# A change to a kernel

A Trainium2 kernel in raw Bass. Each change is traced through the code before it is run; then its result is given, and at the end why.

## The inputs

From the reference program:

~~~python
kernel_name = 'mk_gnn_preln_d1_gnn_r32_f0fe2a'
~~~

The reference program's inputs, by name, type and shape:

~~~text
x: float32 [50000, 160]
src: int32 [25000]
dst: int32 [25000]
edge_attr_32: float32 [25000, 32]
node_vec1: float32 [50000, 1]
L0_gnn_W1: float32 [64, 8, 64]
L0_gnn_W2: float32 [32, 8, 64]
L0_gnn_W3: float32 [64, 8, 32]
L0_gnn_W4: float32 [32, 8, 32]
L0_gnn_Wm: float32 [160, 160]
L0_gnn_bm: float32 [160]
L0_gnn_Wu: float32 [320, 160]
L0_gnn_bu: float32 [160]
~~~

## The kernel

This version passes the check below.

~~~python
import numpy as np
import concourse.bass as bass
from concourse import mybir
from contextlib import ExitStack
N_NODES, N_EDGES = 50000, 25000
D, DE = 160, 32
MUL0, MUL1, MB = 64, 32, 8
P = 128
EPS = 1e-5
RPP = 8
GROUP = P * RPP
NG = -(-N_NODES // GROUP)
TAIL_ROWS = N_NODES - (NG - 1) * GROUP
TAIL_P = TAIL_ROWS // RPP
TAIL_A = TAIL_P // 16 * 16
XS = 4
TPC = 4
CHUNK = TPC * P
NC = -(-N_EDGES // CHUNK)
E_PAD = NC * CHUNK
OUT_ROWS = N_NODES + P
C_S1 = 1.0 / np.sqrt(2.0) / np.sqrt(MUL0 * MB)
C_S2 = 1.0 / np.sqrt(2.0) / (np.sqrt(3.0) * np.sqrt(MUL1 * MB))
C_V1 = 1.0 / np.sqrt(2.0) / np.sqrt(MUL0 * MB)
C_V2 = 1.0 / np.sqrt(2.0) / np.sqrt(MUL1 * MB)
def gnn_program(nc, x, dst_cols, src_cols, src_rows, attr_t, w1, w2, w3, w4, wm_bm_t, wu_top_blocks,
                wu_bot, bu, eye, delta, places, spare, out):
    f32, i32 = mybir.dt.float32, mybir.dt.int32
    ALU, ACT = mybir.AluOpType, mybir.ActivationFunctionType
    ctx = ExitStack()
    def sb(name, shape, dt=f32):
        return ctx.enter_context(nc.sbuf_tensor(name, shape, dt))
    def sem(name):
        return ctx.enter_context(nc.semaphore(name))
    with ctx:
        bank = [ctx.enter_context(nc.psum_tensor(f"bank{i}", [P, 512], f32)) for i in range(8)]
        ident = sb("ident", [P, P])
        deltas = sb("deltas", [P, MUL1])
        place = sb("place", [P, TPC + 1])
        spare_row = sb("spare_row", [P, 1])
        w1_raw, w1_sb = sb("w1_raw", [P, 4, MUL0]), sb("w1_sb", [P, 4, MUL0])
        w2_raw, w2_sb = sb("w2_raw", [P, 2, MUL0]), sb("w2_sb", [P, 2, MUL0])
        w3_raw, w3_sb = sb("w3_raw", [P, 2, P]), sb("w3_sb", [P, 2, P])
        w4_raw, w4_sb = sb("w4_raw", [P, 2, MUL1]), sb("w4_sb", [P, 2, MUL1])
        wmT_a, wmT_b = sb("wmT_a", [P, D + 1]), sb("wmT_b", [D - P, D + 1])
        wub_a, wub_b = sb("wub_a", [P, D]), sb("wub_b", [D - P, D])
        wc_s, wc_v = sb("wc_s", [P, D]), sb("wc_v", [3 * MUL1 + 1, D])
        wut = sb("wut", [P, 8, D])
        bu_all = sb("bu_all", [P, D])
        eps_ap, one = sb("eps_ap", [P, 1]), sb("one", [P, 1])
        x_sb = sb("x_sb", [P, XS, RPP, D])
        y_sb = sb("y_sb", [P, 2, RPP, D])
        xb = sb("xb", [P, 2, RPP, D])
        hn = sb("hn", [P, 2, 2, 4 * D])
        hT = sb("hT", [P, 2, 5 * P])
        bst = sb("bst", [P, RPP, 6])
        mv = sb("mv", [P, RPP, 2])
        std = sb("std", [P, RPP])
        r0, r1, r2 = sb("r0", [P, RPP]), sb("r1", [P, RPP]), sb("r2", [P, RPP])
        rstd = sb("rstd", [P, 2, RPP])
        nbias = sb("nbias", [P, 2, RPP])
        node_ln = (r0, r1, r2, rstd, nbias)
        dst_sb = sb("dst_sb", [P, 2, TPC], i32)
        src_sb = sb("src_sb", [P, 2, TPC], i32)
        src_f = sb("src_f", [P, 2, TPC])
        src_row = sb("src_row", [P, 2, CHUNK], i32)
        attr = sb("attr", [P, 2, 8, CHUNK])
        xg = sb("xg", [P, 2, TPC, D])
        e_bst, e_mv, e_std = sb("e_bst", [P, TPC, 6]), sb("e_mv", [P, TPC, 2]), sb("e_std", [P, TPC])
        e_rstd, e_nbias = sb("e_rstd", [P, 2, TPC]), sb("e_nbias", [P, 2, TPC])
        edge_ln = (sb("e_r0", [P, TPC]), sb("e_r1", [P, TPC]), sb("e_r2", [P, TPC]), e_rstd, e_nbias)
        hg = sb("hg", [P, 2, TPC, 5, 4, 32])
        xsT = sb("xsT", [P, CHUNK])
        xv2 = sb("xv2", [P, CHUNK])
        p_xs = sb("p_xs", [P, 2, 2, CHUNK])
        p_v2 = sb("p_v2", [P, 3, 2, CHUNK])
        p_d = sb("p_d", [P, 3, 2, CHUNK])
        p_y = sb("p_y", [P, 2, 3, CHUNK])
        equal = sb("equal", [P, 2, TPC, P])
        to_spare, neg_src = sb("to_spare", [P, 2, TPC]), sb("neg_src", [P, TPC])
        apart = sb("apart", [P, TPC, P])
        shift = sb("shift", [P, 2, TPC])
        row_i = sb("row_i", [P, 2, TPC], i32)
        tp_s = sb("tp_s", [P, CHUNK])
        tp_v = sb("tp_v", [3 * MUL1 + 1, CHUNK])
        raw_msg = sb("raw_msg", [P, TPC, D + 1])
        msg = sb("msg", [P, 2, TPC, D + 1])
        zero_rows = sb("zero_rows", [P, D])
        w_in, w_in2 = sem("w_in"), sem("w_in2")
        wut_ready, bu_in, xb_ready = sem("wut_ready"), sem("bu_in"), sem("xb_ready")
        w_ready = sem("w_ready")
        wc_mm = sem("wc_mm")
        x_in = [sem(f"x_in{s}") for s in range(XS)]
        y_out = [sem(f"y_out{s}") for s in range(2)]
        stats_done, mv_ready, std_ready = sem("stats_done"), sem("mv_ready"), sem("std_ready")
        rstd_step, norm_ready = sem("rstd_step"), sem("norm_ready")
        h_ready, hT_full, hT_ready, out_full, y_ready = (
            sem(n) for n in ("h_ready", "hT_full", "hT_ready", "out_full", "y_ready"))
        prep = sem("prep")
        dst_in = [sem(f"dst_in{s}") for s in range(2)]
        src_in = [sem(f"src_in{s}") for s in range(2)]
        attr_in = [sem(f"attr_in{s}") for s in range(2)]
        xg_in = [sem(f"xg_in{s}") for s in range(2)]
        g_stats, g_mv, g_std, g_step, g_norm, g_h = (
            sem(n) for n in ("g_stats", "g_mv", "g_std", "g_step", "g_norm", "g_h"))
        front_full, taken = sem("front_full"), sem("taken")
        s_full, v_full, raw_full, msg_full = (sem(n) for n in ("s_full", "v_full", "raw_full", "msg_full"))
        xsT_ready, xv2_ready, s_ready, v_ready, raw_ready, msg_ready = (
            sem(n) for n in ("xsT_ready", "xv2_ready", "s_ready", "v_ready", "raw_ready", "msg_ready"))
        d_ready, pool_d1, pool_d = sem("d_ready"), sem("pool_d1"), sem("pool_d")
        eq_ready, eq_step, place_ready = sem("eq_ready"), sem("eq_step"), sem("place_ready")
        row_step, row_ready = sem("row_step"), sem("row_ready")
        spare_in = sem("spare_in")
        added = sem("added")
        msg_free = sem("msg_free")
        passed_dve, passed_pool = sem("passed_dve"), sem("passed_pool")
        block = ctx.enter_context(nc.Block())
        def bcast(ap, shape):
            return ap.broadcast_to(shape)
        def hg_block(s, t, n):
            return hg[:, s, t, n].rearrange("p b a -> p (b a)")
        def rows_of(dram, g):
            return dram[bass.ds(g * GROUP, GROUP), :].rearrange("(p r) d -> p r d", r=RPP)
        TB = (NG - 1) * GROUP
        def tail_of(dram, p0, p1):
            return dram[TB + p0 * RPP:TB + p1 * RPP, :].rearrange("(p r) d -> p r d", r=RPP)
        def newton(eng, ns, var, mean, s, std, ln, std_sem, value, step, step0, done):
            r0, r1, r2, rstd, nbias = ln
            eng.wait_ge(std_sem, value)
            nc.vector.reciprocal(r0[:], std[:]).then_inc(step, 1)
            eng.wait_ge(step, step0 + 1)
            ns.scalar_tensor_tensor(r1[:], var, EPS, r0[:], ALU.add, ALU.mult).then_inc(step, 1)
            eng.wait_ge(step, step0 + 2)
            ns.scalar_tensor_tensor(r2[:], r1[:], -0.5, r0[:], ALU.mult, ALU.mult).then_inc(step, 1)
            eng.wait_ge(step, step0 + 3)
            ns.scalar_tensor_tensor(rstd[:, s], r2[:], 1.5, r0[:], ALU.add, ALU.mult).then_inc(step, 1)
            eng.wait_ge(step, step0 + 4)
            ns.scalar_tensor_tensor(nbias[:, s], mean, -1.0, rstd[:, s], ALU.mult, ALU.mult).then_inc(done, 1)
        N_W, N_W2 = 2, 11
        @block.sync
        def _(sp):
            node_loads = [(ident[:], eye), (wut[:], wu_top_blocks)]
            edge_loads = [
                (deltas[:], delta), (place[:], places), (spare_row[:], spare),
                (w1_raw[:], w1), (w2_raw[:], w2), (w3_raw[:], w3), (w4_raw[:], w4),
                (wmT_a[:], wm_bm_t[0:P, :]), (wmT_b[:], wm_bm_t[P:D, :]),
                (wub_a[:], wu_bot[0:P, :]), (wub_b[:], wu_bot[P:D, :]),
            ]
            assert len(node_loads) == N_W and len(edge_loads) == N_W2
            sp.dma_start(x_sb[:, 0], rows_of(x, 0)).then_inc(x_in[0], 16)
            sp.dma_start(bu_all[:], bu.partition_broadcast(P)).then_inc(bu_in, 16)
            for dst, src in node_loads:
                sp.dma_start(dst, src).then_inc(w_in, 16)
            for g in range(1, XS):
                sp.dma_start(x_sb[:, g], rows_of(x, g)).then_inc(x_in[g], 16)
            for dst, src in edge_loads:
                sp.dma_start(dst, src).then_inc(w_in2, 16)
            def edge_load(c, j, gathered=None, reused=True):
                s, z = j % 2, (j + 1) % 2
                if gathered is not None:
                    sp.wait_ge(xg_in[z], gathered)
                    sp.dma_start(dst_sb[:, z], dst_cols[c + 1]).then_inc(dst_in[z], 16)
                if reused:
                    sp.wait_ge(eq_ready, c - 1)
                sp.dma_start(src_sb[:, s], src_cols[c]).then_inc(src_in[s], 16)
                sp.dma_start(src_row[:, s], src_rows[c].partition_broadcast(P)).then_inc(src_in[s], 16)
                if reused:
                    sp.wait_ge(taken, 6 * (c - 1))
                    sp.wait_ge(pool_d, c - 1)
                for b in range(4):
                    if reused:
                        sp.wait_ge(*((taken, 6 * c - 5), (g_norm, c + 1), (d_ready, 2 * c - 1), (d_ready, 2 * c))[b])
                    sp.dma_start(attr[32 * b:32 * b + 32, s], attr_t[c, b].partition_broadcast(32)).then_inc(attr_in[s], 16)
            for c in range(2):
                sp.dma_start(dst_sb[:, c], dst_cols[c]).then_inc(dst_in[c], 16)
            edge_load(0, 0, reused=False)
            def store(g, j):
                sp.wait_ge(y_ready, (g + 1) * 4)
                sp.dma_start(rows_of(out, g), y_sb[:, j % 2]).then_inc(y_out[j % 2], 16)
            def load(g, j):
                sp.dma_start(x_sb[:, j % XS], rows_of(x, g)).then_inc(x_in[j % XS], 16)
            with sp.Fori(0, (NG - 5) // XS) as q:
                for j in range(XS):
                    store(q * XS + j, j)
                    load(q * XS + j + XS, j)
            for g in range(NG - 5, NG - 1):
                store(g, g)
                if g + XS == NG - 1:
                    sp.dma_start(x_sb[0:TAIL_A, g % XS], tail_of(x, 0, TAIL_A)).then_inc(x_in[g % XS], 16)
                    sp.dma_start(x_sb[TAIL_A:TAIL_P, g % XS], tail_of(x, TAIL_A, TAIL_P)).then_inc(x_in[g % XS], 16)
            sp.wait_ge(y_ready, NG * 4)
            s = (NG - 1) % 2
            sp.dma_start(tail_of(out, 0, TAIL_A), y_sb[0:TAIL_A, s]).then_inc(y_out[s], 16)
            sp.dma_start(tail_of(out, TAIL_A, TAIL_P), y_sb[TAIL_A:TAIL_P, s]).then_inc(y_out[s], 16)
            edge_load(1, 1, 64, reused=False)
            with sp.Fori(0, (NC - 3) // 2) as m:
                edge_load(2 * m + 2, 2, 64 * m + 64)
                edge_load(2 * m + 3, 3, 64 * m + 128)
            edge_load(NC - 1, NC - 1)
            sp.wait_ge(added, 16 * (1 + TPC * NC))
        @block.tensor
        def _(pe):
            pe.wait_ge(w_in, 16 * N_W)
            def transpose_half(n, s, half):
                pe.wait_ge(h_ready, n + 1)
                for b in range(5):
                    o = bank[half][:, b * P:b * P + P] if b < 4 else bank[2 + half][:, 0:P]
                    last = nc.tensor.transpose(o, hn[:, s, half, b * P:b * P + P], ident[:])
                last.then_inc(hT_full, 1)
            def update_half(n, half, first=False):
                pe.wait_ge(hT_ready, n + 1)
                for t in range(2):
                    if not first:
                        pe.wait_ge(y_ready, 2 * n + t - 3)
                    o = bank[4 + 2 * half + t]
                    for pair in range(2):
                        r = 2 * pair + t
                        for u in range(2):
                            last = nc.tensor.matmul(
                                o[:, pair * D:pair * D + D], hT[:, half, (r + u) * P:(r + u) * P + P], wut[:, 2 * r + u],
                                start=(pair == 0 and u == 0), stop=(pair == 1 and u == 1), skip_group_check=True)
                    last.then_inc(out_full, 1)
            def node_group(g, j):
                transpose_half(2 * g, j % 2, 0)
                update_half(2 * g - 1, 1)
                transpose_half(2 * g + 1, j % 2, 1)
                update_half(2 * g, 0)
            transpose_half(0, 0, 0)
            transpose_half(1, 0, 1)
            pe.wait_ge(wut_ready, 1)
            update_half(0, 0, first=True)
            transpose_half(2, 1, 0)
            update_half(1, 1, first=True)
            transpose_half(3, 1, 1)
            update_half(2, 0)
            with pe.Fori(0, (NG - 3) // 2) as q:
                node_group(2 * q + 2, 2)
                node_group(2 * q + 3, 3)
            node_group(NG - 1, NG - 1)
            update_half(2 * NG - 1, 1)
            def front_x(s, pos, n):
                for t in range(TPC):
                    last = nc.tensor.transpose(bank[pos][:, t * P:t * P + P], hg_block(s, t, n), ident[:])
                last.then_inc(front_full, 1)
            def front_y(pos, j):
                nc.tensor.matmul(bank[pos][:], w3_sb[:, j, :], xsT[:], start=True, stop=True).then_inc(front_full, 1)
            def scalars(w, n, p, first=False, last=False):
                for j in range(2):
                    mm = nc.tensor.matmul(bank[4][MUL0 * j:MUL0 * j + MUL0, :], w[:, n(j), :], p[:, j, :],
                                          start=first, stop=last)
                if last:
                    mm.then_inc(s_full, 1)
            def vectors(w, p, first=False, last=False):
                for i in range(3):
                    mm = nc.tensor.matmul(bank[5][MUL1 * i:MUL1 * i + MUL1, :], w, p(i), start=first, stop=last)
                return mm
            def messages(half):
                for u in range(2):
                    t = 2 * half + u
                    nc.tensor.matmul(bank[6][:, u * D:u * D + D], tp_s[:, t * P:t * P + P], wc_s[:],
                                     start=(u == 0), stop=False, skip_group_check=True)
                    mm = nc.tensor.matmul(bank[6][:, u * D:u * D + D], tp_v[:, t * P:t * P + P], wc_v[:],
                                          start=False, stop=(u == 1), skip_group_check=True)
                mm.then_inc(raw_full, 1)
            def merge(half, z):
                for u in range(2):
                    t = 2 * half + u
                    mm = nc.tensor.matmul(bank[7][:, u * (D + 1):(u + 1) * (D + 1)], equal[:, z, t, :], raw_msg[:, t, :],
                                          start=(u == 0), stop=(u == 1), skip_group_check=True)
                mm.then_inc(msg_full, 1)
            def combine_weights():
                for rows, o, p0 in ((slice(0, MUL0), bank[6], 0), (slice(0, MUL0), bank[6], MUL0),
                                    (slice(MUL0, D + 1), bank[7], 0)):
                    p1 = p0 + rows.stop - rows.start
                    nc.tensor.matmul(o[p0:p1, 0:D], wmT_a[:, rows], wub_a[:], start=True, stop=False)
                    nc.tensor.matmul(o[p0:p1, 0:D], wmT_b[:, rows], wub_b[:], start=False, stop=True).then_inc(wc_mm, 1)
            def edge_chunk(k, j, front=True, back=True):
                s, z = j % 2, (j + 1) % 2
                if front:
                    pe.wait_ge(g_h, k + 1)
                    if back:
                        pe.wait_ge(xv2_ready, k)
                    front_x(s, 0, 0)
                    if back:
                        pe.wait_ge(taken, 6 * k - 1)
                    front_x(s, 1, 1)
                    front_x(s, 3, 3)
                    if back:
                        pe.wait_ge(taken, 6 * k)
                    front_x(s, 2, 2)
                if back:
                    pe.wait_ge(pool_d1, k)
                    scalars(w2_sb, lambda j: j, p_d[:, 2], last=True)
                if not back:
                    pe.wait_ge(y_ready, 4 * NG)
                    pe.wait_ge(w_ready, 4)
                if back:
                    pe.wait_ge(taken, 6 * k)
                    pe.wait_ge(pool_d, k)
                    pe.wait_ge(v_ready, k)
                    vectors(deltas[:], lambda i: p_y[:, 0, i], first=True)
                    vectors(deltas[:], lambda i: p_y[:, 1, i])
                    vectors(w4_sb[:, 0, :], lambda i: p_v2[:, i, 0])
                    vectors(w4_sb[:, 1, :], lambda i: p_v2[:, i, 1], last=True).then_inc(v_full, 1)
                if front:
                    pe.wait_ge(taken, 6 * k + 1)
                    pe.wait_ge(s_ready, k + 1)
                    scalars(w1_sb, lambda j: j, p_xs[:, 0], first=True)
                    pe.wait_ge(taken, 6 * k + 2)
                    scalars(w1_sb, lambda j: 2 + j, p_xs[:, 1])
                    pe.wait_ge(xsT_ready, 2 * k + 1)
                    front_x(s, 0, 4)
                if back:
                    if not front or isinstance(k, int):
                        pe.wait_ge(place_ready, 1)
                        pe.wait_ge(w_ready, 7)
                    pe.wait_ge(s_ready, k + 1)
                    pe.wait_ge(v_ready, k + 1)
                    pe.wait_ge(raw_ready, 2 * k)
                    messages(0)
                if front:
                    pe.wait_ge(xsT_ready, 2 * k + 2)
                    front_y(1, 0)
                if back:
                    pe.wait_ge(eq_ready, k)
                    pe.wait_ge(raw_ready, 2 * k + 1)
                    pe.wait_ge(msg_ready, 2 * k)
                    merge(0, z)
                    messages(1)
                if not back:
                    combine_weights()
                if front:
                    pe.wait_ge(taken, 6 * k + 4)
                    front_y(2, 1)
                    pe.wait_ge(d_ready, 2 * k + 2)
                    scalars(w2_sb, lambda j: j, p_d[:, 0])
                if back:
                    pe.wait_ge(raw_ready, 2 * k + 2)
                    pe.wait_ge(msg_ready, 2 * k + 1)
                    merge(1, z)
            edge_chunk(0, 0, back=False)
            edge_chunk(1, 1)
            with pe.Fori(0, (NC - 3) // 2) as m:
                edge_chunk(2 * m + 2, 2)
                edge_chunk(2 * m + 3, 3)
            edge_chunk(NC - 1, NC - 1)
            edge_chunk(NC, NC, front=False)
        @block.scalar
        def _(act):
            def node_sqrt(g):
                act.wait_ge(mv_ready, g + 1)
                nc.scalar.activation(std[:], mv[:, :, 1], ACT.Sqrt, bias=eps_ap[:]).then_inc(std_ready, 1)
            def node_norm(g, j, half):
                s = j % 2
                act.wait_ge(norm_ready, g + 1)
                for t in range(4 * half, 4 * half + 4):
                    at = D * (t % 4)
                    last = nc.scalar.activation(hn[:, s, half, at:at + D], x_sb[:, j % XS, t], ACT.Relu,
                                                bias=nbias[:, s, t:t + 1], scale=rstd[:, s, t:t + 1])
                last.then_inc(h_ready, 1)
            def node_evac(n, half):
                act.wait_ge(hT_full, n + 1)
                nc.scalar.activation(hT[:, half, 0:4 * P], bank[half][:], ACT.Copy)
                nc.scalar.activation(hT[:, half, 4 * P:5 * P], bank[2 + half][:, 0:P], ACT.Copy).then_inc(hT_ready, 1)
            def node_group(g, j, norm_next=True, sqrt_next=True):
                node_norm(g, j, 1)
                node_evac(2 * g, 0)
                if norm_next:
                    node_norm(g + 1, j + 1, 0)
                node_evac(2 * g + 1, 1)
                if sqrt_next:
                    node_sqrt(g + 2)
            act.wait_ge(prep, 1)
            nc.scalar.activation(e_std[:, 0:1], eps_ap[:], ACT.Sqrt)
            node_sqrt(0)
            node_norm(0, 0, 0)
            node_sqrt(1)
            node_group(0, 0)
            act.wait_ge(w_in2, 16 * N_W2)
            nc.scalar.activation(w1_sb[:], w1_raw[:], ACT.Copy, scale=float(C_S1)).then_inc(w_ready, 1)
            nc.scalar.activation(w2_sb[:], w2_raw[:], ACT.Copy, scale=float(C_S2)).then_inc(w_ready, 1)
            nc.scalar.activation(w3_sb[:], w3_raw[:], ACT.Copy, scale=float(C_V1)).then_inc(w_ready, 1)
            nc.scalar.activation(w4_sb[:], w4_raw[:], ACT.Copy, scale=float(C_V2)).then_inc(w_ready, 1)
            with act.Fori(0, (NG - 5) // 4) as q:
                for j in range(1, 5):
                    node_group(4 * q + j, j)
            for g in range(NG - 4, NG - 1):
                node_group(g, g, sqrt_next=g + 2 < NG)
            def edge_sqrt(c):
                act.wait_ge(g_mv, c + 1)
                nc.scalar.activation(e_std[:], e_mv[:, :, 1], ACT.Sqrt, bias=eps_ap[:]).then_inc(g_std, 1)
            def edge_norm(c, j, tiles, free=True):
                s = j % 2
                if tiles[0] == 0:
                    act.wait_ge(g_norm, c + 1)
                    if free:
                        act.wait_ge(front_full, 7 * c - 9)
                for t in tiles:
                    norm = dict(bias=e_nbias[:, s, t:t + 1], scale=e_rstd[:, s, t:t + 1])
                    sc = xg[:, s, t, 0:MUL0].rearrange("p (n a) -> p n a", n=2)
                    vc = xg[:, s, t, MUL0:D].rearrange("p (a i) -> p i a", i=3)
                    nc.scalar.activation(hg[:, s, t, 0:2], sc.unsqueeze(2).broadcast_to([P, 2, 4, 32]), ACT.Relu, **norm)
                    last = nc.scalar.activation(hg[:, s, t, 2:5], vc.unsqueeze(2).broadcast_to([P, 3, 4, 32]), ACT.Relu, **norm)
                if t == TPC - 1:
                    last.then_inc(g_h, 1)
            def equality(k, j, arrived):
                s = j % 2
                act.wait_ge(src_in[s], 2 * arrived)
                if not (isinstance(k, int) and k < 2):
                    act.wait_ge(row_ready, k - 1)
                nc.scalar.activation(src_f[:, s], src_sb[:, s], ACT.Copy)
                nc.scalar.activation(to_spare[:, s], src_sb[:, s], ACT.Identity, scale=-1.0, bias=spare_row[:])
                nc.scalar.activation(neg_src[:], src_sb[:, s], ACT.Copy, scale=-1.0).then_inc(eq_step, 1)
                act.wait_ge(eq_step, 2 * k + 1)
                for t in range(TPC):
                    last = nc.scalar.activation(apart[:, t], src_row[:, s, t * P:t * P + P], ACT.Square, bias=neg_src[:, t:t + 1])
                last.then_inc(eq_step, 1)
            def equality_end(k, j):
                s = j % 2
                act.wait_ge(eq_step, 2 * k + 2)
                nc.scalar.activation(equal[:, s], apart[:], ACT.Relu, scale=-1.0, bias=one[:]).then_inc(eq_ready, 1)
            def raw_out(k, half):
                act.wait_ge(raw_full, 2 * k - 1 + half)
                nc.scalar.activation(raw_msg[:, 2 * half:2 * half + 2, 0:D],
                                     bank[6][:, 0:2 * D].rearrange("p (t d) -> p t d", t=2),
                                     ACT.Copy).then_inc(raw_ready, 1)
            def msg_out(k, z, half):
                act.wait_ge(msg_full, 2 * k - 1 + half)
                if half == 0:
                    act.wait_ge(msg_free, k)
                nc.scalar.activation(
                    msg[:, z, 2 * half:2 * half + 2],
                    bank[7][:, 0:2 * (D + 1)].rearrange("p (t d) -> p t d", t=2),
                    ACT.Copy).then_inc(msg_ready, 1)
            def edge_chunk(k, j, arrived, front=True, back=True, ahead=True):
                s, z = j % 2, (j + 1) % 2
                if front:
                    for h in range(2):
                        act.wait_ge(front_full, 7 * k + 1 + h)
                        nc.scalar.activation(xsT[32 * h:32 * h + 32], bank[h][32 * h:32 * h + 32, :],
                                             ACT.Copy).then_inc(xsT_ready, 1)
                if back:
                    act.wait_ge(s_full, k)
                    nc.scalar.activation(tp_s[:], bank[4][:], ACT.Copy).then_inc(s_ready, 1)
                if front:
                    equality(k, j, arrived)
                if ahead:
                    edge_sqrt(k + 1)
                if front:
                    equality_end(k, j)
                if back:
                    act.wait_ge(v_full, k)
                    nc.scalar.activation(tp_v[0:3 * MUL1], bank[5][0:3 * MUL1, :], ACT.Copy).then_inc(v_ready, 1)
                if ahead:
                    edge_norm(k + 1, j + 1, [0], free=back)
                if front:
                    act.wait_ge(front_full, 7 * k + 5)
                    if back:
                        act.wait_ge(pool_d, k)
                    nc.scalar.activation(xv2[:], bank[0][:], ACT.Copy).then_inc(xv2_ready, 1)
                if back:
                    raw_out(k, 0)
                if ahead:
                    edge_norm(k + 1, j + 1, [1, 2], free=back)
                if back:
                    msg_out(k, z, 0)
                    raw_out(k, 1)
                if ahead:
                    edge_norm(k + 1, j + 1, [3], free=back)
                if back:
                    msg_out(k, z, 1)
                else:
                    act.wait_ge(wc_mm, 3)
                    nc.scalar.activation(wc_s[0:MUL0], bank[6][0:MUL0, 0:D], ACT.Copy).then_inc(w_ready, 1)
                    nc.scalar.activation(wc_s[MUL0:P], bank[6][MUL0:P, 0:D], ACT.Copy).then_inc(w_ready, 1)
                    nc.scalar.activation(wc_v[:], bank[7][0:3 * MUL1 + 1, 0:D], ACT.Copy).then_inc(w_ready, 1)
            act.sem_inc(s_ready, 1)
            act.sem_inc(v_ready, 1)
            act.sem_inc(raw_ready, 2)
            act.sem_inc(msg_ready, 2)
            edge_sqrt(0)
            node_group(NG - 1, NG - 1, norm_next=False, sqrt_next=False)
            edge_norm(0, 0, range(TPC), free=False)
            edge_chunk(0, 0, 16, back=False)
            edge_chunk(1, 1, 16)
            with act.Fori(0, (NC - 5) // 2) as m:
                edge_chunk(2 * m + 2, 2, 16 * m + 32)
                edge_chunk(2 * m + 3, 3, 16 * m + 32)
            edge_chunk(NC - 3, NC - 3, 16 * (NC // 2))
            edge_chunk(NC - 2, NC - 2, 16 * (NC // 2))
            edge_chunk(NC - 1, NC - 1, 16 * (NC // 2) + 16, ahead=False)
            edge_chunk(NC, NC, 0, front=False, ahead=False)
        @block.vector
        def _(dve):
            nc.vector.memset(eps_ap[:], EPS)
            nc.vector.memset(one[:], 1.0)
            nc.vector.memset(tp_v[3 * MUL1:3 * MUL1 + 1, :], 1.0)
            nc.vector.memset(xsT[MUL0:P, :], 0.0)
            nc.vector.memset(zero_rows[:], 0.0).then_inc(prep, 1)
            def add_identity():
                dve.wait_ge(w_in, 16 * N_W)
                for r in range(4):
                    ranges = [(32 * r, P)] if r != 1 else [(32, 64), (64, P)]
                    for a, b in ranges:
                        nc.vector.tensor_tensor(wut[a:b, 2 * r, a - 32 * r:b - 32 * r], wut[a:b, 2 * r, a - 32 * r:b - 32 * r],
                                                ident[a:b, a:b], ALU.add)
                    b, c0 = 32 * r + 32, P - 32 * r
                    last = nc.vector.tensor_tensor(wut[0:b, 2 * r + 1, c0:c0 + b], wut[0:b, 2 * r + 1, c0:c0 + b],
                                                   ident[0:b, 0:b], ALU.add)
                last.then_inc(wut_ready, 1)
            def node_stats(g, j, arrived):
                s = j % 2
                dve.wait_ge(x_in[j % XS], arrived)
                for t in range(RPP):
                    last = nc.vector.bn_stats(bst[:, t], x_sb[:, j % XS, t])
                last.then_inc(stats_done, 1)
                dve.wait_ge(stats_done, g + 1)
                dve.sem_inc(passed_dve, 1)
                for t in range(RPP):
                    last = nc.vector.bn_aggr(mv[:, t], bst[:, t])
                last.then_inc(mv_ready, 1)
            def node_newton(g, j):
                newton(dve, nc.vector, mv[:, :, 1], mv[:, :, 0], j % 2, std, node_ln, std_ready, g + 1,
                       rstd_step, 4 * g, norm_ready)
            def node_add(g, j, half, y_free=None):
                s = j % 2
                if half == 0:
                    dve.wait_ge(xb_ready, g + 1)
                if y_free is not None and half == 0:
                    dve.wait_ge(y_out[s], y_free)
                for b in range(2 * half, 2 * half + 2):
                    dve.wait_ge(out_full, 4 * g + b + 1)
                    r0_, r1_ = 4 * (b // 2) + b % 2, 4 * (b // 2) + 4
                    nc.vector.tensor_tensor(
                        y_sb[:, s, r0_:r1_:2], bank[4 + b][:, 0:2 * D].rearrange("p (t d) -> p t d", t=2),
                        xb[:, s, r0_:r1_:2], ALU.add).then_inc(y_ready, 1)
            def node_group(g, j, arrived=None, y_free=None):
                if arrived is not None:
                    node_stats(g + 2, j + 2, arrived)
                node_add(g, j, 0, y_free)
                if arrived is not None:
                    node_newton(g + 2, j + 2)
                node_add(g, j, 1)
            def edge_stats(c, j, arrived):
                dve.wait_ge(xg_in[j % 2], arrived)
                for t in range(TPC):
                    last = nc.vector.bn_stats(e_bst[:, t], xg[:, j % 2, t])
                last.then_inc(g_stats, 1)
                dve.wait_ge(g_stats, c + 1)
                dve.sem_inc(passed_dve, 1)
                for t in range(TPC):
                    last = nc.vector.bn_aggr(e_mv[:, t], e_bst[:, t])
                last.then_inc(g_mv, 1)
            def edge_newton(c, j):
                newton(dve, nc.vector, e_mv[:, :, 1], e_mv[:, :, 0], j % 2, e_std, edge_ln, g_std, c + 1,
                       g_step, 4 * c, g_norm)
            node_stats(0, 0, 16)
            node_newton(0, 0)
            node_stats(1, 1, 16)
            node_newton(1, 1)
            add_identity()
            for g in range(2):
                node_group(g, g, 16)
            with dve.Fori(0, (NG - 5) // 4) as q:
                for j in range(2, 6):
                    node_group(4 * q + j, j, 16 * q + 16 * ((j + 2) // XS) + 16, 32 * q + 16 * (j // 2))
            for g in range(NG - 3, NG):
                last = g + 2 == NG - 1
                node_group(g, g, 16 * ((g + 2) // XS + 1) + 16 if last else None, 16 * (g // 2))
                if last:
                    edge_stats(0, 0, 64)
                if g == NG - 2:
                    edge_newton(0, 0)
            def times(o, pos, a):
                n = a.shape[1]
                return nc.vector.tensor_tensor(o, bank[pos][:].unsqueeze(1).broadcast_to([P, n, CHUNK]), a, ALU.mult)
            def rows(c, j):
                s = j % 2
                dve.wait_ge(msg_ready, 2 * c + 4)
                nc.vector.scalar_tensor_tensor(shift[:, s], msg[:, s, :, D], place[:, TPC:TPC + 1], to_spare[:, s],
                                               ALU.is_gt, ALU.mult).then_inc(row_step, 1)
                dve.wait_ge(row_step, c + 1)
                nc.vector.tensor_tensor(row_i[:, s], shift[:, s], src_f[:, s], ALU.add).then_inc(row_ready, 1)
            def edge_chunk(k, j, arrived, arrived2, prev=True, ahead=True):
                s = j % 2
                if not (isinstance(k, int) and k < 2):
                    rows(k - 2, j)
                dve.wait_ge(attr_in[s], 4 * arrived)
                for h in range(2):
                    dve.wait_ge(xsT_ready, 2 * k + 1 + h)
                    times(p_xs[:, h], h, attr[:, s, 0:2]).then_inc(taken, 1)
                    if ahead and h == 0:
                        edge_stats(k + 1, j + 1, arrived2)
                if ahead:
                    edge_newton(k + 1, j + 1)
                for n, i in enumerate((1, 0)):
                    dve.wait_ge(front_full, 7 * k + 3 + n)
                    product = times(p_d[:, i], 2 + i, attr[:, s, 2 + 2 * i:4 + 2 * i])
                    if n == 1:
                        product.then_inc(d_ready, 1)
                    if prev and n == 0:
                        dve.wait_ge(v_full, k)
                    times(p_v2[:, i], 2 + i, attr[:, s, 0:2]).then_inc(taken, 1)
                dve.wait_ge(d_ready, 2 * k + 1)
                nc.vector.tensor_tensor(p_d[:, 0], p_d[:, 0], p_d[:, 1], ALU.add).then_inc(d_ready, 1)
                for u in range(2):
                    dve.wait_ge(front_full, 7 * k + 6 + u)
                    times(p_y[:, u], 1 + u, attr[:, s, 2 + u:8:2]).then_inc(taken, 1)
            dve.wait_ge(w_in2, 16 * N_W2)
            nc.vector.tensor_copy(raw_msg[:, :, D], place[:, 0:TPC]).then_inc(place_ready, 1)
            edge_chunk(0, 0, 16, 64, prev=False)
            edge_chunk(1, 1, 16, 128)
            with dve.Fori(0, (NC - 5) // 2) as m:
                edge_chunk(2 * m + 2, 2, 16 * m + 32, 64 * m + 128)
                edge_chunk(2 * m + 3, 3, 16 * m + 32, 64 * m + 192)
            n = NC // 2
            edge_chunk(NC - 3, NC - 3, 16 * n, 64 * n)
            edge_chunk(NC - 2, NC - 2, 16 * n, 64 * n + 64)
            edge_chunk(NC - 1, NC - 1, 16 * n + 16, 0, ahead=False)
            rows(NC - 2, NC - 2)
            rows(NC - 1, NC - 1)
        @block.gpsimd
        def _(pool):
            pool.wait_ge(prep, 1)
            pool.sem_inc(msg_free, 2)
            pool.dma_start(out[N_NODES:OUT_ROWS, :], zero_rows[:]).then_inc(added, 16)
            def gather(s, t):
                nc.gpsimd.indirect_dma_start(
                    out=xg[:, s, t], out_offset=None, in_=x,
                    in_offset=bass.IndirectOffsetOnAxis(ap=dst_sb[:, s, t:t + 1], axis=0)).then_inc(xg_in[s], 16)
            def scatter(k2, s, t):
                if t == 0:
                    pool.wait_ge(row_ready, k2 + 1)
                pool.wait_ge(added, 64 * k2 + 16 * t + 16)
                pool.sem_inc(passed_pool, 1)
                nc.gpsimd.indirect_dma_start(
                    out=out, out_offset=bass.IndirectOffsetOnAxis(ap=row_i[:, s, t:t + 1], axis=0),
                    in_=msg[:, s, t, 0:D], in_offset=None, compute_op=ALU.add).then_inc(added, 16)
            def product(o, s, n, done):
                nc.gpsimd.tensor_tensor(o, xv2[:].unsqueeze(1).broadcast_to([P, 2, CHUNK]),
                                        attr[:, s, n:n + 2], ALU.mult).then_inc(done, 1)
            def edge_chunk(k, j, arrived, arrived_attr, gathers=True, products=True, scatters=True):
                s = j % 2
                first = isinstance(k, int) and k == 0
                if scatters:
                    scatter(k - 2, s, 0)
                if gathers:
                    pool.wait_ge(dst_in[s], arrived)
                    pool.wait_ge(g_h, k + 1)
                    pool.sem_inc(passed_pool, 1)
                    gather(s, 0)
                    gather(s, 1)
                if scatters:
                    scatter(k - 2, s, 1)
                if gathers:
                    gather(s, 2)
                    gather(s, 3)
                if scatters:
                    scatter(k - 2, s, 2)
                if products:
                    pool.wait_ge(attr_in[s], arrived_attr)
                    pool.wait_ge(xv2_ready, k + 1)
                    product(p_d[:, 2], s, 6, pool_d1)
                if scatters:
                    scatter(k - 2, s, 3)
                if products:
                    if not first:
                        pool.wait_ge(v_full, k)
                    product(p_v2[:, 2], s, 0, pool_d)
                if scatters:
                    pool.wait_ge(added, 64 * k - 48)
                    pool.sem_inc(msg_free, 1)
            def add_bias(g, j, arrived, reused=True):
                pool.wait_ge(x_in[j % XS], arrived)
                if reused:
                    pool.wait_ge(y_ready, 4 * (g - 1))
                nc.gpsimd.tensor_tensor(xb[:, j % 2], x_sb[:, j % XS], bu_all[:].unsqueeze(1).broadcast_to([P, RPP, D]),
                                        ALU.add).then_inc(xb_ready, 1)
            pool.wait_ge(bu_in, 16)
            for g in range(2):
                add_bias(g, g, 16, reused=False)
            for s in range(2):
                pool.wait_ge(dst_in[s], 16)
                pool.sem_inc(passed_pool, 1)
                for t in range(TPC):
                    gather(s, t)
            with pool.Fori(0, (NG - 5) // 4) as q:
                for j in range(2, 6):
                    add_bias(4 * q + j, j, 16 * q + 16 * (j // XS) + 16)
            for g in range(NG - 3, NG):
                add_bias(g, g, 16 * (g // XS) + (32 if g == NG - 1 else 16))
            edge_chunk(0, 0, 32, 64, scatters=False)
            edge_chunk(1, 1, 32, 64, scatters=False)
            pool.wait_ge(y_out[0], 16 * ((NG + 1) // 2) + 16)
            pool.wait_ge(y_out[1], 16 * (NG // 2))
            with pool.Fori(0, (NC - 5) // 2) as m:
                edge_chunk(2 * m + 2, 2, 16 * m + 48, 64 * m + 128)
                edge_chunk(2 * m + 3, 3, 16 * m + 48, 64 * m + 128)
            edge_chunk(NC - 3, NC - 3, 16 * (NC // 2) + 16, 64 * (NC // 2))
            edge_chunk(NC - 2, NC - 2, 0, 64 * (NC // 2), gathers=False)
            edge_chunk(NC - 1, NC - 1, 0, 64 * (NC // 2) + 64, gathers=False)
            edge_chunk(NC, NC, 0, 0, gathers=False, products=False)
            edge_chunk(NC + 1, NC + 1, 0, 0, gathers=False, products=False)
def kernel(**inputs):
    import numpy as _np
    import concourse.bacc as _bacc
    from concourse import mybir as _mybir
    from concourse.bass_utils import run_bass_kernel_spmd as _run
    get = lambda n: _np.ascontiguousarray(inputs[n])
    pad = E_PAD - N_EDGES
    dst = _np.concatenate([get("dst"), _np.zeros(pad, _np.int32)])
    src = _np.concatenate([get("src"), (N_NODES + _np.arange(N_EDGES, E_PAD) % P).astype(_np.int32)])
    attr = _np.concatenate([get("edge_attr_32"), _np.zeros((pad, DE), _np.float32)])
    order = _np.array([[MB * kind and (MB + 3 * b + kind - 1) or b for kind in range(4) for b in (4 * 0 + b4, 4 + b4)]
                       for b4 in range(4)])
    attr_t = attr[:, order.ravel()].reshape(NC, CHUNK, 4, 8).transpose(0, 2, 3, 1)
    hid = _np.concatenate([_np.arange(MUL0)] + [MUL0 + i + 3 * _np.arange(MUL1) for i in range(3)])
    w1, w2, w3, w4 = (get(f"L0_gnn_W{i}") for i in (1, 2, 3, 4))
    wm, wu = get("L0_gnn_Wm"), get("L0_gnn_Wu")
    eye = _np.eye(D, dtype=_np.float32)
    zeros = _np.zeros((P, D), _np.float32)
    arrays = {
        "x": get("x"),
        "dst_cols": dst.reshape(NC, TPC, P).transpose(0, 2, 1),
        "src_cols": src.reshape(NC, TPC, P).transpose(0, 2, 1),
        "src_rows": src.reshape(NC, CHUNK),
        "attr_t": attr_t,
        "w1": w1.reshape(2, 32, 2, 4, MUL0).transpose(3, 1, 0, 2, 4).reshape(P, 4, MUL0),
        "w2": w2.reshape(32, 2, 4, MUL0).transpose(2, 0, 1, 3).reshape(P, 2, MUL0),
        "w3": _np.concatenate([w3.reshape(MUL0, 2, P), zeros[:MUL0, 0:P, None].transpose(0, 2, 1).repeat(2, axis=1)]),
        "w4": w4.reshape(32, 2, 4, MUL1).transpose(2, 0, 1, 3).reshape(P, 2, MUL1),
        "wm_bm_t": _np.concatenate([wm[hid], get("L0_gnn_bm").reshape(1, D)]).T,
        "wu_top_blocks": _np.stack([b for r in range(4) for b in (
            _np.concatenate([zeros[:32 * r], wu[:P - 32 * r]]),
            _np.concatenate([wu[P - 32 * r:D], zeros[:96 - 32 * r]]))], axis=1),
        "wu_bot": wu[D:], "bu": get("L0_gnn_bu").reshape(D), "eye": eye[:P, :P],
        "delta": _np.tile(eye[:MUL1, :MUL1], (4, 1)),
        "places": (2.0 ** (60 - _np.arange(P, dtype=_np.float64)).reshape(P, 1) * [[1] * TPC + [2.5]]).astype(_np.float32),
        "spare": (N_NODES + _np.arange(P, dtype=_np.float32)).reshape(P, 1),
    }
    nc = _bacc.Bacc("TRN2", target_bir_lowering=False, num_devices=1)
    args = {}
    for name, a in arrays.items():
        arrays[name] = a = _np.ascontiguousarray(a)
        args[name] = nc.dram_tensor(name, a.shape, _mybir.dt.from_np(a.dtype), kind="ExternalInput").ap()
    out = nc.dram_tensor("out", (OUT_ROWS, D), _mybir.dt.float32, kind="ExternalOutput").ap()
    gnn_program(nc, *args.values(), out)
    got = _run(nc, [arrays], core_ids=[0]).results[0]["out"]
    return got[:N_NODES]
~~~

## The check

Each version is built for the chip and then run in the instruction-level simulator with its race detector on. The run must end, and the outputs must be finite and agree with the reference within bounds. A version can fail by a data race, a semaphore race, a deadlock, NaN or inf, wrong values, a read of memory that it has not written, or a refusal by the build. The simulator fills memory that was never written with NaN and refuses most reads of bytes that still belong to an earlier tile.

## Change 1, to the kernel above

~~~diff
--- before.py
+++ after.py
@@ -48,6 +48,7 @@
         wut = sb("wut", [P, 8, D])
         bu_all = sb("bu_all", [P, D])
         eps_ap, one = sb("eps_ap", [P, 1]), sb("one", [P, 1])
+        minus_half, three_halves, minus_one = (sb(n, [P, 1]) for n in ("minus_half", "three_halves", "minus_one"))
         x_sb = sb("x_sb", [P, XS, RPP, D])
         y_sb = sb("y_sb", [P, 2, RPP, D])
         xb = sb("xb", [P, 2, RPP, D])
@@ -55,11 +56,10 @@
         hT = sb("hT", [P, 2, 5 * P])
         bst = sb("bst", [P, RPP, 6])
         mv = sb("mv", [P, RPP, 2])
-        std = sb("std", [P, RPP])
-        r0, r1, r2 = sb("r0", [P, RPP]), sb("r1", [P, RPP]), sb("r2", [P, RPP])
+        var_eps, r0, nmean = sb("var_eps", [P, RPP]), sb("r0", [P, RPP]), sb("nmean", [P, RPP])
+        r1, r2, r3, r4 = (sb(n, [P, RPP]) for n in ("r1", "r2", "r3", "r4"))
         rstd = sb("rstd", [P, 2, RPP])
         nbias = sb("nbias", [P, 2, RPP])
-        node_ln = (r0, r1, r2, rstd, nbias)
         dst_sb = sb("dst_sb", [P, 2, TPC], i32)
         src_sb = sb("src_sb", [P, 2, TPC], i32)
         src_f = sb("src_f", [P, 2, TPC])
@@ -347,9 +347,6 @@
             edge_chunk(NC, NC, front=False)
         @block.scalar
         def _(act):
-            def node_sqrt(g):
-                act.wait_ge(mv_ready, g + 1)
-                nc.scalar.activation(std[:], mv[:, :, 1], ACT.Sqrt, bias=eps_ap[:]).then_inc(std_ready, 1)
             def node_norm(g, j, half):
                 s = j % 2
                 act.wait_ge(norm_ready, g + 1)
@@ -362,19 +359,15 @@
                 act.wait_ge(hT_full, n + 1)
                 nc.scalar.activation(hT[:, half, 0:4 * P], bank[half][:], ACT.Copy)
                 nc.scalar.activation(hT[:, half, 4 * P:5 * P], bank[2 + half][:, 0:P], ACT.Copy).then_inc(hT_ready, 1)
-            def node_group(g, j, norm_next=True, sqrt_next=True):
+            def node_group(g, j, norm_next=True):
                 node_norm(g, j, 1)
                 node_evac(2 * g, 0)
                 if norm_next:
                     node_norm(g + 1, j + 1, 0)
                 node_evac(2 * g + 1, 1)
-                if sqrt_next:
-                    node_sqrt(g + 2)
             act.wait_ge(prep, 1)
             nc.scalar.activation(e_std[:, 0:1], eps_ap[:], ACT.Sqrt)
-            node_sqrt(0)
             node_norm(0, 0, 0)
-            node_sqrt(1)
             node_group(0, 0)
             act.wait_ge(w_in2, 16 * N_W2)
             nc.scalar.activation(w1_sb[:], w1_raw[:], ACT.Copy, scale=float(C_S1)).then_inc(w_ready, 1)
@@ -385,7 +378,7 @@
                 for j in range(1, 5):
                     node_group(4 * q + j, j)
             for g in range(NG - 4, NG - 1):
-                node_group(g, g, sqrt_next=g + 2 < NG)
+                node_group(g, g)
             def edge_sqrt(c):
                 act.wait_ge(g_mv, c + 1)
                 nc.scalar.activation(e_std[:], e_mv[:, :, 1], ACT.Sqrt, bias=eps_ap[:]).then_inc(g_std, 1)
@@ -479,7 +472,7 @@
             act.sem_inc(raw_ready, 2)
             act.sem_inc(msg_ready, 2)
             edge_sqrt(0)
-            node_group(NG - 1, NG - 1, norm_next=False, sqrt_next=False)
+            node_group(NG - 1, NG - 1, norm_next=False)
             edge_norm(0, 0, range(TPC), free=False)
             edge_chunk(0, 0, 16, back=False)
             edge_chunk(1, 1, 16)
@@ -494,6 +487,9 @@
         def _(dve):
             nc.vector.memset(eps_ap[:], EPS)
             nc.vector.memset(one[:], 1.0)
+            nc.vector.memset(minus_half[:], -0.5)
+            nc.vector.memset(three_halves[:], 1.5)
+            nc.vector.memset(minus_one[:], -1.0)
             nc.vector.memset(tp_v[3 * MUL1:3 * MUL1 + 1, :], 1.0)
             nc.vector.memset(xsT[MUL0:P, :], 0.0)
             nc.vector.memset(zero_rows[:], 0.0).then_inc(prep, 1)
@@ -510,18 +506,19 @@
                 last.then_inc(wut_ready, 1)
             def node_stats(g, j, arrived):
                 s = j % 2
+                if not (isinstance(g, int) and g == 0):
+                    dve.wait_ge(mv_ready, g)
                 dve.wait_ge(x_in[j % XS], arrived)
                 for t in range(RPP):
                     last = nc.vector.bn_stats(bst[:, t], x_sb[:, j % XS, t])
                 last.then_inc(stats_done, 1)
                 dve.wait_ge(stats_done, g + 1)
+                if not (isinstance(g, int) and g == 0):
+                    dve.wait_ge(norm_ready, g)
                 dve.sem_inc(passed_dve, 1)
                 for t in range(RPP):
                     last = nc.vector.bn_aggr(mv[:, t], bst[:, t])
                 last.then_inc(mv_ready, 1)
-            def node_newton(g, j):
-                newton(dve, nc.vector, mv[:, :, 1], mv[:, :, 0], j % 2, std, node_ln, std_ready, g + 1,
-                       rstd_step, 4 * g, norm_ready)
             def node_add(g, j, half, y_free=None):
                 s = j % 2
                 if half == 0:
@@ -538,8 +535,6 @@
                 if arrived is not None:
                     node_stats(g + 2, j + 2, arrived)
                 node_add(g, j, 0, y_free)
-                if arrived is not None:
-                    node_newton(g + 2, j + 2)
                 node_add(g, j, 1)
             def edge_stats(c, j, arrived):
                 dve.wait_ge(xg_in[j % 2], arrived)
@@ -555,9 +550,7 @@
                 newton(dve, nc.vector, e_mv[:, :, 1], e_mv[:, :, 0], j % 2, e_std, edge_ln, g_std, c + 1,
                        g_step, 4 * c, g_norm)
             node_stats(0, 0, 16)
-            node_newton(0, 0)
             node_stats(1, 1, 16)
-            node_newton(1, 1)
             add_identity()
             for g in range(2):
                 node_group(g, g, 16)
@@ -676,9 +669,29 @@
                     pool.wait_ge(y_ready, 4 * (g - 1))
                 nc.gpsimd.tensor_tensor(xb[:, j % 2], x_sb[:, j % XS], bu_all[:].unsqueeze(1).broadcast_to([P, RPP, D]),
                                         ALU.add).then_inc(xb_ready, 1)
+            def node_newton(g, j):
+                s = j % 2
+                def step(n, out, a, b, op):
+                    if n:
+                        pool.wait_ge(rstd_step, 7 * g + n)
+                    b = b if b.shape[1] == RPP else b.broadcast_to([P, RPP])
+                    return nc.gpsimd.tensor_tensor(out, a, b, op)
+                pool.wait_ge(mv_ready, g + 1)
+                step(0, nmean[:], mv[:, :, 0], minus_one[:], ALU.mult)
+                step(0, var_eps[:], mv[:, :, 1], eps_ap[:], ALU.add).then_inc(rstd_step, 1)
+                step(1, r0[:], var_eps[:], minus_half[:], ALU.pow).then_inc(rstd_step, 1)
+                step(2, r1[:], var_eps[:], r0[:], ALU.mult).then_inc(rstd_step, 1)
+                step(3, r2[:], r1[:], r0[:], ALU.mult).then_inc(rstd_step, 1)
+                step(4, r3[:], r2[:], minus_half[:], ALU.mult).then_inc(rstd_step, 1)
+                step(5, r4[:], r3[:], three_halves[:], ALU.add).then_inc(rstd_step, 1)
+                step(6, rstd[:, s], r4[:], r0[:], ALU.mult).then_inc(rstd_step, 1)
+                step(7, nbias[:, s], nmean[:], rstd[:, s], ALU.mult).then_inc(norm_ready, 1)
+            for g in range(2):
+                node_newton(g, g)
             pool.wait_ge(bu_in, 16)
             for g in range(2):
                 add_bias(g, g, 16, reused=False)
+            node_newton(2, 2)
             for s in range(2):
                 pool.wait_ge(dst_in[s], 16)
                 pool.sem_inc(passed_pool, 1)
@@ -687,7 +700,10 @@
             with pool.Fori(0, (NG - 5) // 4) as q:
                 for j in range(2, 6):
                     add_bias(4 * q + j, j, 16 * q + 16 * (j // XS) + 16)
+                    node_newton(4 * q + j + 1, j + 1)
             for g in range(NG - 3, NG):
+                if g + 1 < NG:
+                    node_newton(g + 1, g + 1)
                 add_bias(g, g, 16 * (g // XS) + (32 if g == NG - 1 else 16))
             edge_chunk(0, 0, 32, 64, scatters=False)
             edge_chunk(1, 1, 32, 64, scatters=False)
~~~

### Trace

1. Hunks in order.
- SBUF: adds `minus_half`, `three_halves`, `minus_one` [P,1]. `std` and the `node_ln` tuple go. `var_eps`, `nmean`, `r3`, `r4` [P,RPP] arrive, while `rstd`, `nbias` keep two slots.
- ACT: `node_sqrt` and all its calls go, with `sqrt_next`; `std_ready` loses its increments.
- DVE: three memsets before `prep`. `node_stats` gains `wait_ge(mv_ready, g)` and `wait_ge(norm_ready, g)`. `node_newton` and its calls go.
- Pool: new `node_newton`, nine `tensor_tensor` ops on `mv`, `rstd_step` (7 per group), `norm_ready`. Called for 0 and 1, for 2 after `add_bias(1)`, for g+1 after `add_bias(g)` in the loop, and before `add_bias(g)` in the tail.

2. New names. `minus_half`, `three_halves`, `minus_one` and `eps_ap` are written on DVE before `zero_rows`, whose memset carries `prep`. Pool executes `pool.wait_ge(prep, 1)` first, so every constant is written before its read. Each intermediate is written under the name read: `nmean`, `var_eps`, `r0`, `r1`, `r2`, `r3`, `r4`. The bytes added per partition are few (about 12 + 4*32 less what goes), so no sum is needed.

3. Legality. All operands of the Pool ops are SBUF fp32, and the Trainium skill's PSUM page bars Pool only from PSUM. Shapes: `mv[:, :, 0]` is [P,8]; [P,1] constants are broadcast to [P,8]; `rstd[:, s]` is [P,8]. Whether `ALU.pow` is accepted by a Pool `tensor_tensor` the Trainium skill does not say; this stays a residual risk of refusal.

4. Arithmetic. `r0 = (var+eps)^-0.5`, `r3 = -0.5*(var+eps)*r0^2`, `r4 = r3 + 1.5`, `rstd = r4*r0`, `nbias = -mean*rstd`. At exact r0, r4 = 1. Values agree with the old formula.

5. Counts of `rstd_step`. Increments come from var_eps, r0, r1, r2, r3, r4, rstd: seven. `step(n)` waits 7g+n; g=0 ends at 7, g=1 waits 8..14, g=48 ends at 343. Each read follows its producer's increment. `nmean` has no increment of its own, but every core runs its share of var_eps after its share of nmean, on the same partitions, and var_eps's increment needs all cores. `nbias` waits 7g+7, so it reads a finished nmean.

6. Reuse of `mv`. Could `bn_aggr(g)` overwrite `mv` while Pool reads group g-1? DVE waits `norm_ready >= g`, which is the nbias of g-1, after both mv reads. The single `bst` is covered by `wait_ge(mv_ready, g)`. Reuse of `nmean` and `r0` by g+1 starts after `mv_ready >= g+2`, which required `norm_ready >= g+1`; the old readers are done.

7. Deadlock? Pool issues newton(2) before the loop, newton(3) after `add_bias(2)` (needs `y_ready >= 4`). DVE group 0 runs stats(2) with `norm_ready >= 2` and then add(0), which needs newton(0), newton(1) and `xb_ready` 1. Group 1 runs stats(3) with `norm_ready >= 3`, given by newton(2). Middle: newton(21) follows `add_bias(20)`, needing `y_ready >= 76` (groups 0..18), and stats(21) sits in DVE group 19 after add(18). Tail: NG=49, the loop covers add_bias 2..45 and newton 3..46; then newton(47), add_bias(46), newton(48), add_bias(47), add_bias(48). stats(48) is in DVE group 46 after add(45), whose xb is already issued. No cycle.

8. Removed waits. The old `node_sqrt(g+2)` was issued on ACT after `node_norm(g, j, 1)`, and its `std_ready` increment was awaited before the DVE newton of g+2. That chain also protected the rstd/nbias slot: ACT had finished its group-g reads before g+2 wrote slot g%2. What replaces it?

9. First trip, newton(2), slot 0. It writes `rstd[:, 0]` and `nbias[:, 0]`. Readers of the old contents are ACT's `node_norm(0,0,0)` and `node_norm(0,·,1)`, with `scale=rstd[:, s, t:t + 1]` and `bias=nbias[:, s, t:t + 1]`. Pool's waits before the write are: `prep`, `norm_ready`-producing newton(0), newton(1), `bu_in`, `x_in[0]`, `x_in[1]`, then `mv_ready >= 3` and newton(2)'s own `rstd_step` waits. DVE's stats(2) is the first thing in `node_group(0)`, ahead of `node_add(0)`. It waits `mv_ready >= 2`, `x_in[2] >= 16`, `norm_ready >= 2`; before it stand `w_in` and the identity adds. The load into `x_sb[:, 2]` is among the initial ones and waits for nothing. No `h_ready`, `hT_ready`, `out_full` or `y_ready` is in that chain. ACT may still be before or inside group 0's eight ACTIVATEs when Pool overwrites their scale and bias. Nothing orders the two.

10. Is that only a start-up defect? For newton(4), slot 0, the readers are norm(2,0) and norm(2,1). `add_bias(3)` waits `y_ready >= 8`. The last of these needs `update_half(3, 1)`, issued by PE after `transpose_half(4)`, which waits `h_ready >= 5`, the increment of norm(2,0). Half 0 is thus ordered. norm(2,1) gives `h_ready` 6, and no line awaits that. `mv_ready >= 5` comes from stats(4), at the head of DVE group 2, whose `x_in[0]` load follows store(0) only. The writes to tiles 4..7 of slot 0 stay unordered with norm(2,1). The same holds in the middle: newton(20) against norm(18,1).

11. Remaining places. `add_bias` still reads `x_sb` before its reload: `load(g+4)` follows `y_ready` of group g, which needs `xb_ready`. The edge path keeps `e_std`, `g_step`, `g_norm` and its own `edge_sqrt`. `norm_ready` now has Pool as sole incrementer, with threshold waits, so no semaphore has mixed sources.

12. Weighing. The missing order on `rstd` and `nbias` exists on every schedule and is first met at newton(2), early in the run. A stale-value result would need Pool actually to overtake ACT, which is less certain than the unordered pair itself. The only earlier candidate is a refusal of `pow`, which no printed line supports. Forecast: the race detector should report Pool's write of the slot against ACT's read.

Verdict before the run: it fails with a data race (chance of passing: 7 in 100).

### Result

The version failed with a data race.

~~~text
RaceCondition: Single-core race (core 0)
WRITE(rstd) without proper synchronization with prior op READ(rstd) which is Activation instruction #2, but this WRITE is only synchronized with Activation instructions through #0.
Prior Instruction I-990 : ACT Activation wait:S[norm_ready]>=1 out=[dt.float32@hn_set:[[2560, 128], [1, 160]]] in=[dt.float32@x_sb_set:[[5120, 128], [1, 160]], dt.float32@nbias_set:[[16, 128], [1, 1]], dt.float32@rstd_set:[[16, 128], [1, 1]], 0] func=ActivationFunctionType.Relu 
Current Instruction I-2376 :  PL TensorTensor wait:S[rstd_step]>=20 out=[dt.float32@rstd_set:[[16, 128], [1, 8]]] in=[dt.float32@r4_set:[[8, 128], [1, 8]], dt.float32@r0_set:[[8, 128], [1, 8]]] op=AluOpType.mult  update:S[rstd_step]++1
~~~

## Trying a fix

Step 9 found it: Pool's `rstd_step` wait of 20 is 7*2+6, the rstd write of `node_newton(2, 2)`, against the ACTIVATE waiting `norm_ready` 1. Step 10 covers later groups. Before writing either slot, Pool needs `h_ready >= 2 * (g - 1)`, the increment ending `node_norm` of g-2, half 1.

~~~diff
--- before.py
+++ after.py
@@ -677,4 +677,6 @@
                     b = b if b.shape[1] == RPP else b.broadcast_to([P, RPP])
                     return nc.gpsimd.tensor_tensor(out, a, b, op)
+                if not (isinstance(g, int) and g < 2):
+                    pool.wait_ge(h_ready, 2 * (g - 1))
                 pool.wait_ge(mv_ready, g + 1)
                 step(0, nmean[:], mv[:, :, 0], minus_one[:], ALU.mult)
~~~

The wait covers both `rstd` and `nbias`, in loop and tail. The new risk is deadlock: norm(g-2,1) follows evac(2g-5), whose transpose stands behind update_half(2g-7), needing `y_ready` 4g-16. That needs groups only through g-5, and newton(g-2) is already issued, so no cycle closes. The `mv`, `bst` and temporary reuses appear ordered by `norm_ready` and `mv_ready`. A hidden semaphore fault or wrong values from the power step remain possible, but less likely than a pass. Chance of passing: 88 in 100.

The patched version passed the check.

The run confirms that the wait cures the race on `rstd` and `nbias` and that no deadlock or wrong values follow in the simulator; the patched version was not run on a chip. Placed at the head of `node_newton`, it also orders steps 0 to 5, which touch neither slot, after ACT's `node_norm` of g-2. Just before `step(6, ...)`, the first write of a slot, is another place; that was not run.

## Why change 1 failed

The deciding rule is the Trainium skill's overview: engines are independent and ordered only by semaphores. Before the change ACT issued `node_sqrt(g + 2)` after `node_norm(g, j, 1)`, and the newton on DVE waited for its `std_ready` increment before rewriting the slot. A chip is exposed too: if ACT lags, some of group g's tiles may be normalised with the statistics of group g+2. How often that would occur is not run.

The trace in hindsight. The forecast was right, and by the real cause. Step 8 found the lost `std_ready` path and step 9 decided the case. Step 10 also holds on recount: `y_ready` >= 8 reaches back only to `h_ready` 5, while `node_norm(2, ·, 1)` gives 6, so the fault recurs in later groups; the patched version waits for exactly 6 at g=4. The words of step 10 that "no line awaits that" are too wide: PE's `transpose_half(5)` waits for 6, and only the chain that leads to newton(4) does not. The open doubt in step 3, whether `ALU.pow` is accepted in a Pool `tensor_tensor`, is settled for the build and simulator, since the patched version keeps that line and passed. The no-cycle finding of step 7 fits that pass as well, although the patched version has one more wait.

To carry over. When a hand-off between engines is deleted, check whether it also proved the readers of a reused buffer finished. With two slots, every write of a slot must be ordered after the last read of the group two back, for example by the reader's own semaphore or by a chain of waits that starts from it.
